# A change to a kernel

A Trainium2 kernel in Tile for eight cores. Each change is traced through the code before it is run; then its result is given, and at the end why.

## The inputs

From the reference program:

~~~python
kernel_name = 'mk_adaln_d2_jaxref_r8_d7e0b1'
~~~

The reference program's inputs, by name, type and shape, before any split over the cores:

~~~text
L0_attn_x: bfloat16 [1, 2048, 128]
L0_attn_W_q: bfloat16 [128, 128]
L0_attn_W_dkv: bfloat16 [128, 32]
L0_attn_W_uk: bfloat16 [32, 128]
L0_attn_W_uv: bfloat16 [32, 128]
L0_attn_W_o: bfloat16 [128, 128]
L0_attn_ln_gamma: bfloat16 [32]
L0_attn_ln_beta: bfloat16 [32]
L0_ffn_Wr: bfloat16 [8, 128]
L0_ffn_W1: bfloat16 [8, 128, 512]
L0_ffn_W2: bfloat16 [8, 512, 128]
L0_c: bfloat16 [1, 128]
L0_wmod: bfloat16 [128, 768]
L1_attn_Wq: bfloat16 [16, 8, 8]
L1_attn_Wk: bfloat16 [16, 8, 8]
L1_attn_Wv: bfloat16 [16, 8, 8]
L1_attn_Wo: bfloat16 [128, 128]
L1_ffn_gate_w: bfloat16 [8, 128]
L1_ffn_expert_gate: bfloat16 [8, 352, 128]
L1_ffn_expert_up: bfloat16 [8, 352, 128]
L1_ffn_expert_down: bfloat16 [8, 128, 352]
L1_ffn_shared_gate: bfloat16 [352, 128]
L1_ffn_shared_up: bfloat16 [352, 128]
L1_ffn_shared_down: bfloat16 [128, 352]
L1_c: bfloat16 [1, 128]
L1_wmod: bfloat16 [128, 768]
~~~

## The kernel

This version passes the check below. Parts that the changes do not touch are left out, as marked.

~~~python
import math
from contextlib import ExitStack, nullcontext
import numpy as np
import concourse.bass as bass
import concourse.tile as tile
from concourse import mybir
FP32 = mybir.dt.float32
FP16 = mybir.dt.float16
BF16 = mybir.dt.bfloat16
U32 = mybir.dt.uint32
I32 = mybir.dt.int32
AF = mybir.ActivationFunctionType
ALU = mybir.AluOpType
AX = mybir.AxisListType
T, D, H, HD, NC = 2048, 128, 16, 8, 8
Q = T // NC
EPS = 1e-5
GROUPS = [list(range(8))]
BIG = -30000.0
ALL = ("core_a", "core_b", "hbm")
def input_shard_spec():
    return {f"L1_ffn_expert_{n}": (ALL, None, None) for n in ("gate", "up", "down")}
def _tables():
    inv = (1.0 / 10000.0 ** (np.arange(4, dtype=np.float32) / np.float32(4))).astype(np.float32)
    s4 = 8.0 ** -0.25
    rope = np.zeros((NC, 128, 2, Q), np.float32)
    amask = np.zeros((NC, 128, 128), np.float16)
    col = np.zeros((NC, 128, 24), np.float32)
# ... lines 29 to 57 left out
    thr = np.tile(512.0 * np.arange(9, dtype=np.float32)[None], (128, 1))
    iota8 = np.tile(np.arange(8, dtype=np.float32)[None], (128, 1))
    tri = (np.arange(128)[:, None] < np.arange(128)[None, :]).astype(np.float32)
    misc = np.concatenate([bd, thr, iota8, tri, np.eye(128, dtype=np.float32)], axis=1)
    return rope, amask, col, bmask.reshape(128, 64), misc
def kernel(tc, ins, outs):
# ... lines 64 to 71 left out
    V, S, G, PE = nc.vector, nc.scalar, nc.gpsimd, nc.tensor
    pid = nc.sync.partition_id()
    with ExitStack() as st:
        wp = st.enter_context(tc.tile_pool(name="w", bufs=1))
        sp = st.enter_context(tc.tile_pool(name="s", bufs=2))
        def wt(shape, dt, name):
            return wp.tile(shape, dt, name=name)
# ... lines 79 to 91 left out
        misc = wt([128, 16 + 9 + 8 + 128 + 128], FP32, "misc")
        nc.scalar.dma_start(out=misc[:], in_=misc_d[:, :])
        bd, thr, iota8 = misc[:, 0:16], misc[:, 16:25], misc[:, 25:33]
        tri, idf = misc[:, 33:161], misc[:, 161:289]
# ... lines 96 to 99 left out
        lng = wt([32, 2], BF16, "lng")
# ... lines 101 to 104 left out
        col = wt([128, 24], FP32, "col")
        nc.sync.dma_start(out=col[:], in_=col_d[:, :, :][bass.ds(pid, 1)].rearrange("o p f -> (o p) f"))
        rope = wt([128, 2, Q], FP32, "rope")
        nc.sync.dma_start(out=rope[:], in_=rope_d[:, :, :, :][bass.ds(pid, 1)].rearrange("o p a f -> (o p) a f"))
        wq = wt([128, 128], BF16, "wq")
# ... lines 110 to 112 left out
        raw = {}
        for n in ("gate", "up"):
            ra = wt([128, 2, 2, 128], BF16, f"raw_{n}a")
            rb = wt([96, 2, 128], BF16, f"raw_{n}b")
            raw[n] = (ra, rb)
        rdn = wt([128, 2, 352], BF16, "raw_down")
        for j, pre in ((1, "expert"), (0, "shared")):
            for n in ("gate", "up", "down"):
                src = ins[f"L1_ffn_{pre}_{n}"]
                src = src[0] if j else src[:, :]
                if n == "down":
                    nc.sync.dma_start(out=rdn[:, j], in_=src)
                else:
                    nc.sync.dma_start(out=raw[n][0][:, j], in_=src[0:256, :].rearrange("(c p) d -> p c d", p=128))
                    nc.sync.dma_start(out=raw[n][1][:, j], in_=src[256:352, :])
        am = wt([128, 128], FP16, "am")
        nc.sync.dma_start(out=am[:], in_=amask_d[:, :, :][bass.ds(pid, 1)].rearrange("o p f -> (o p) f"))
        bm = wt([128, 2, 32], FP16, "bm")
        nc.sync.dma_start(out=bm[:], in_=bmask_d[:, :].rearrange("p (a b) -> p a b", a=2))
        id16 = wt([128, 128], FP16, "id16")
        nc.sync.dma_start(out=id16[:], in_=id16_d[:, :])
        wo = [wt([128, 128], BF16, f"wo{l}") for l in range(2)]
        nc.sync.dma_start(out=wo[0][:], in_=ins["L0_attn_W_o"][:, :])
        nc.sync.dma_start(out=wo[1][:], in_=ins["L1_attn_Wo"][:, :])
        wqkv1 = wt([128, 3, 8], BF16, "wqkv1")
        for j, n in enumerate("qkv"):
            nc.sync.dma_start(out=wqkv1[:, j], in_=ins[f"L1_attn_W{n}"][:, :, :].rearrange("h d e -> (h d) e"))
        rt = [wt([8, 128], BF16, f"rt{l}") for l in range(2)]
        nc.sync.dma_start(out=rt[0][:], in_=ins["L0_ffn_Wr"][:, :])
        nc.sync.dma_start(out=rt[1][:], in_=ins["L1_ffn_gate_w"][:, :])
        w1 = wt([128, 8, 512], BF16, "w1")
        w2 = wt([128, 8, 4, 128], BF16, "w2")
        def load_ffn0():
            V.tensor_copy(w1[0:1, 0, 0:1], kvf[0:1, 1, 0:1])
            V.tensor_copy(w1[0:1, 4, 0:1], kvf[0:1, 1, 0:1])
            for e in range(0, 8, 2):
                V.tensor_copy(w2[0:1, e, 0, 0:1], kvf[0:1, 1, 0:1])
            for hh in range(2):
                es = slice(4 * hh, 4 * hh + 4)
                nc.sync.dma_start(out=w1[:, es], in_=ins["L0_ffn_W1"][es].rearrange("e d f -> d e f"))
            for hh in range(4):
                es = slice(2 * hh, 2 * hh + 2)
                nc.sync.dma_start(out=w2[:, es], in_=ins["L0_ffn_W2"][es].rearrange("e (c p) d -> p e c d", p=128))
        econst = wt([128, 16], FP32, "econst")
        nhalf = wt([128, 2], FP32, "nhalf")
        G.memset(nhalf[:], -0.5)
        G.memset(econst[:], math.e)
        idb_t = wt([128, 128], BF16, "idb")
        idb = idb_t[:]
        okcnt = wt([1, 1], I32, "okcnt")
        junk = wt([128, 2], FP32, "junk")
        bq = wt([128, 128], FP16, "bq")
        ones32 = wt([128, 128], FP32, "ones32")
        m16 = [wt([128, 2, 128], FP16, f"m16_{i}") for i in range(4)]
        vv = wt([128, 16, 16, 9], BF16, "vv")
        pts = [wt([128, 16, 2, Q], BF16, f"pt{i}") for i in range(2)]
        def padded(src, name):
            dst = wt([src.shape[0], 2, 2, 8, 16], BF16, name)
            G.memset(dst[:], 0.0)
            sv = src[:].rearrange("p (f h d) -> p f h d", f=2, h=8)
            G.tensor_copy(dst[:, 0, :, :, 0:8], sv)
            G.tensor_copy(dst[:, 1, :, :, 0:4], sv[:, :, :, 4:8])
            G.tensor_copy(dst[:, 1, :, :, 4:8], sv[:, :, :, 0:4])
            return dst
        def fills():
            for i in range(4):
                G.memset(m16[i][:], 0.0)
            G.memset(vv[:, :, :, 8:9], 1.0)
            for i in range(2):
                for p in range(8):
                    lo = 128 * (p // 4)
                    if 32 * p > lo:
                        G.memset(pts[i][:, 2 * p : 2 * p + 2, :, lo : 32 * p], 0.0)
            G.memset(bq[:], 0.0)
            G.tensor_copy(bq[:, 0:16], bm[:, 0, 0:16])
            G.memset(ones32[:], 1.0)
        def silu_cols(l, pool):
            c32 = sp.tile([128, 4], FP32, name="c32")
            V.tensor_copy(c32[:, 0:1], cvec[:, l : l + 1])
            S.activation(c32[:, 1:2], c32[:, 0:1], AF.Exp, scale=-1.0)
            V.tensor_scalar(c32[:, 2:3], c32[:, 1:2], 1.0, None, ALU.add)
            V.reciprocal(c32[:, 3:4], c32[:, 2:3])
            cs = wt([128, 128], FP16, f"cs{l}")
            V.tensor_scalar(cs[:], c32[:, 0:1].to_broadcast([128, 128]), c32[:, 3:4], None, ALU.mult)
            mc = wt([128, 4], FP32, f"mc{l}")
            gr = wt([128, 2, 128], FP32, f"gr{l}")
            ps = pool.tile([128, 512], FP32, name="ps_m", tag="misc")
            for j, k in enumerate((0, 1, 3, 4)):
                PE.matmul(ps[:, j : j + 1], wmod[l][:, 128 * k : 128 * k + 128], cs[:, 0:1], start=True, stop=True)
            V.tensor_copy(mc[:], ps[:, 0:4])
            V.tensor_scalar(mc[:, 1:4:2], mc[:, 1:4:2], 1.0, None, ALU.add)
            return mc, lambda: gates(l, cs, gr, pool)
        def gates(l, cs, gr, pool):
            ps = pool.tile([128, 512], FP32, name="ps_g", tag="misc")
            for j, k in enumerate((2, 5)):
                PE.matmul(ps[:, 128 + 128 * j : 256 + 128 * j], cs[:], wmod[l][:, 128 * k : 128 * k + 128], start=True, stop=True)
            graw = sp.tile([128, 2, 128], FP32, name="graw")
            V.tensor_copy(graw[:], ps[:, 128:384].rearrange("p (a b) -> p a b", a=2))
            sg = sp.tile([128, 2, 128], FP32, name="sgn")
            V.tensor_scalar(sg[:], graw[:], 0.0, 2.0, ALU.is_ge, ALU.mult)
            ng = sp.tile([128, 2, 128], FP32, name="nabs")
            V.tensor_scalar(ng[:], graw[:], -1.0, None, ALU.mult)
            V.tensor_tensor(ng[:], ng[:], graw[:], ALU.max)
            V.tensor_scalar(ng[:], ng[:], 0.25, None, ALU.max)
            V.scalar_tensor_tensor(gr[:], sg[:], -1.0, ng[:], ALU.add, ALU.mult)
            woa = wt([128, 128], FP16, f"woa{l}")
            V.tensor_tensor(woa[:], wo[l][:], gr[:, 0], ALU.mult)
            return gr, woa
        def norm(src, name):
            n, f = src.shape[1], src.shape[2]
            bs = sp.tile([128, 2, 6], FP32, name="bs")
            mv = sp.tile([128, 2, 2], FP32, name="mv")
            for t in range(n):
                V.bn_stats(bs[:, t], src[:, t])
                V.bn_aggr(mv[:, t], bs[:, t])
            rs = sp.tile([128, 2], FP32, name="rs")
            G.tensor_scalar(rs[:], mv[:, :, 1], EPS, None, ALU.add)
            G.tensor_tensor(rs[:], rs[:], nhalf[:], ALU.pow)
            xn = sp.tile([128, n, f], FP32, name=name)
            for t in range(n):
                V.tensor_scalar(xn[:, t], src[:, t], mv[:, t, 0:1], rs[:, t : t + 1], ALU.subtract, ALU.mult)
            return xn
        def ht(xn, mc, j, pool, want32=False, tag1="misc", tag2="misc", hfirst=False, **kw):
            ps = [pool.tile([128, 512], FP32, name="ps_t0", tag=tag1, **(kw if tag1 == tag2 else {})), pool.tile([128, 512], FP32, name="ps_t1", tag=tag2, **kw)]
            h = sp.tile([128, Q], FP16, name="hT")
            h32 = sp.tile([128, Q], FP32, name="hT32") if want32 else None
            half = [slice(128 * t, 128 * t + 128) for t in range(2)]
            for t in range(2):
                PE.transpose(ps[t][:, 0:128], xn[:, t], idf)
            bias, scale = mc[:, j : j + 1], mc[:, j + 1 : j + 2]
            if hfirst:
                for out in (h, h32):
                    S.activation(out[:, half[0]], ps[0][:, 0:128], AF.Identity, bias=bias, scale=scale)
                    V.tensor_scalar(out[:, half[1]], ps[1][:, 0:128], scale, bias, ALU.mult, ALU.add)
            elif want32:
                for t in range(2):
                    S.activation(h[:, half[t]], ps[t][:, 0:128], AF.Identity, bias=bias, scale=scale)
                    V.tensor_scalar(h32[:, half[1 - t]], ps[1 - t][:, 0:128], scale, bias, ALU.mult, ALU.add)
            else:
                S.activation(h[:, half[0]], ps[0][:, 0:128], AF.Identity, bias=bias, scale=scale)
                V.tensor_scalar(h[:, half[1]], ps[1][:, 0:128], scale, bias, ALU.mult, ALU.add)
            return h, h32
        kv = wt([128, 3, 8, Q], FP16, "kv")
        kvf = kv[:].rearrange("p h r f -> p h (r f)")
        def perm(ap):
            return ap.rearrange("p (i b) -> p b i", b=16)
        def unp(ap):
            return ap.rearrange("p (b i) -> p b i", i=16)
        def gather(kmine, vmine):
            with tc.collective(replica_groups=GROUPS, shared_outs=[kv[:]], sems=3) as cc:
                srcs = (kmine[:, 0], vmine[:], kmine[:, 1])
                for sem, slot, src in zip(cc.sems, (0, 2, 1), srcs):
                    cc.remote_dma_broadcast_einops(kv[:, slot], src, remote_sem=sem, repeat="R p f -> S p R f")
                for sem, slot in zip(cc.sems, (0, 2, 1)):
                    cc.wait_inc(sem, 16, acquire=[kv[:, slot]])
        def heat(ps, n):
            for _ in range(n):
                PE.matmul(ps, idb, w1[:, 0, 0:256], start=True, stop=True, skip_group_check=True)
        def attention(qm, woa, xres, xname, sub=False, warm=None):
            with tc.tile_pool(name="ps_s", bufs=3, space=bass.MemoryType.PSUM) as pss, tc.tile_pool(
                name="ps_a", bufs=1, space=bass.MemoryType.PSUM
            ) as psa:
                acc = psa.tile([128, 2, 16, 9], FP32, name="acc")
                groups = [(f, i, sd) for f in range(2) for sd in range(2) for i in range(2)]
                qe = {}
                def fill(f, sd, unit, q_ap):
                    ps = pss.tile([128, 2, 512], FP32, name="S")
# ... lines 280 to 304 left out
                def run(*gens):
                    live = list(gens)
                    while live:
                        live = [x for x in live if next(x, 0) is None]
                mxa = {}
                def mfill(n, unit):
                    f, i, sd = groups[n]
                    return fill(f, sd, unit, qm[:, f, i])
                def efill(n, unit):
                    f, i, sd = groups[n]
                    return fill(f, sd, unit, qe[n])
                def mstep(n, unit, views, via_act):
                    for p, ps in zip(unit, views):
                        if p == 0:
                            mxa[n] = sp.tile([128, 2, 2, Q], FP16, name="mx")
                            S.activation(mxa[n][:], ps, AF.Copy)
                            continue
                        a = mxa[n][:, :, :, 32 * p : Q]
                        if via_act and p < 4:
                            cp = sp.tile([128, 2, 2, Q], FP16, name="mcp")
                            S.activation(cp[:, :, :, 32 * p : Q], ps, AF.Copy)
                            ps = cp[:, :, :, 32 * p : Q]
                        V.tensor_tensor(a, ps, a, ALU.max)
                mfs = {}
                def mf_a(n):
                    mfs[n] = mm = sp.tile([128, 2, Q], FP16, name="mm")
                    V.tensor_tensor(mm[:], mxa[n][:, :, 0], mxa[n][:, :, 1], ALU.max)
                def mf_b(n):
                    f, i, sd = groups[n]
                    mm = mfs[n]
                    tp = psa.tile([128, 2, 2, 128], FP16, name="tp")
                    for g in range(2):
                        for t in range(2):
                            PE.transpose(tp[:, t, g], mm[:, g, 128 * t : 128 * t + 128], id16[:])
                    V.tensor_reduce(
                        m16[2 * sd + i][:].rearrange("p t (g c) -> p t g c", g=4)[:, :, 2 * sd : 2 * sd + 2, 16 * i + 8], tp[:], AX.X, ALU.max, negate=True
                    )
                def mf_d(n):
                    f, i, sd = groups[n]
                    tq = psa.tile([128, 2, 2, 128], FP16, name="tp")
                    for t in range(2):
                        PE.transpose(tq[:, 0, t], m16[2 * sd + i][:, t], id16[:])
                    qe[n] = sp.tile([128, Q], FP16, name="qe", bufs=3)
                    V.tensor_tensor(qe[n][:].rearrange("p (t q) -> p t q", t=2), tq[:, 0], qm[:, f, i].rearrange("p (t q) -> p t q", t=2), ALU.add)
                def estep(n, unit, views):
                    pt = pts[n % 2]
                    for p, ps in zip(unit, views):
                        S.activation(pt[:, 2 * p : 2 * p + 2, :, 32 * p : Q].rearrange("p e g q -> p g e q"), ps, AF.Exp)
# ... lines 353 to 370 left out
                def load_vv():
                    for bq in range(2):
                        tp = pss.tile([128, 2, 512], FP32, name="S")[:].rearrange("p a b -> p (a b)").bitcast(FP16)
                        for bb in range(8):
                            b = 8 * bq + bb
                            PE.transpose(tp[:, 128 * bb : 128 * bb + 128], kvf[:, 2, bass.ds(b, 128, 16)], id16[:])
                        src = tp[:, 0:1024].rearrange("p (b h d) -> p b h d", b=8, h=16)
                        S.activation(vv[:, 8 * bq : 8 * bq + 8, :, 0:8], src, AF.Copy)
                def vv_piece(j):
                    tp = psa.tile([128, 2, 2, 128], FP16, name="tp")[:].rearrange("p a b c -> p (a b) c")
                    for bb in range(4):
                        PE.transpose(tp[:, bb], kvf[:, 2, bass.ds(4 * j + bb, 128, 16)], id16[:])
                    V.tensor_copy(vv[:, 4 * j : 4 * j + 4, :, 0:8], tp.rearrange("p b (h d) -> p b h d", h=16))
                def mfirst(*ns):
                    f, _, sd = groups[ns[0]]
                    ps = pss.tile([128, 2, 512], FP32, name="S")
# ... lines 387 to 431 left out
                    def quota(k, es):
                        done[es] = done.get(es, 0) + 1
                        return done[es] <= 2
# ... lines 435 to 457 left out
                with tc.manual_schedule():
                    hs = pss.tile([128, 2, 512], FP32, name="S")[:, 0, 0:256]
                    if sub:
                        okv = sp.tile([128, 2, 2, 16], FP32, name="okv")
                        V.tensor_scalar(okv[:, 0], acc[:, :, :, 8], 1e30, None, ALU.is_le)
                        V.tensor_scalar(okv[:, 1], acc[:, :, :, 8], 1e-25, None, ALU.is_ge)
                        okr = sp.tile([128, 1], FP32, name="okr")
                        V.tensor_reduce(okr[:], okv[:].rearrange("p a t h -> p (a t h)"), AX.X, ALU.min)
                        okp = psa.tile([128, 2, 2, 128], FP16, name="tp")[:].rearrange("p a b c -> p (a b c)").bitcast(FP32)
                        PE.matmul(okp[0:1, 0:1], okr[:], ones32[:, 0:1], start=True, stop=True)
                        V.tensor_copy(okcnt[:], okp[0:1, 0:1])
                    li = sp.tile([128, 2, 16], FP32, name="li")
                    V.reciprocal(li[:], acc[:, :, :, 8])
                    o = sp.tile([128, 2, 16, 8], FP16, name="o")
# ... lines 472 to 474 left out
                    tp = psa.tile([128, 2, 2, 128], FP16, name="tp")
                    for t in range(2):
                        PE.transpose(tp[:, 0, t], o[:, t].rearrange("p h d -> p (h d)"), id16[:])
                    ot = sp.tile([128, 2, 128], FP16, name="ot")
                    V.tensor_copy(ot[:], tp[:, 0])
                    heat(hs, 2)
                    ps = pss.tile([128, 2, 512], FP32, name="S")
# ... lines 482 to 485 left out
                return xo
        def mask_q(qr, qm):
            for i in range(2):
                V.tensor_scalar(qm[:, :, i], qr[:], col[:, i : i + 1], None, ALU.mult)
        def top2(lg, name, then=None):
            mx = sp.tile([128, 2, 8], FP32, name="t2v")
            ix = sp.tile([128, 2, 8], U32, name="t2i")
            for t in range(2):
                V.max(mx[:, t], lg[:, t])
            if then is not None:
                then(mx)
            for t in range(2):
                V.max_index(ix[:, t], mx[:, t], lg[:, t])
            ixf = sp.tile([128, 2, 8], FP32, name="t2f")
            V.tensor_copy(ixf[:], ix[:])
            oh = sp.tile([128, 2, 2, 8], FP32, name=name)
            V.tensor_tensor(
                oh[:],
                iota8.unsqueeze(1).unsqueeze(1).to_broadcast([128, 2, 2, 8]),
                ixf[:].rearrange("p t k -> p k t")[:, 0:2].unsqueeze(3).to_broadcast([128, 2, 2, 8]),
                ALU.is_equal,
            )
            return oh, mx
        def router_w(l, pool):
            r16 = sp.tile([8, 128], FP32, name="r32")
            V.tensor_copy(r16[:], rt[l][:])
            ps = pool.tile([128, 512], FP32, name="ps_r", tag="misc")
            PE.transpose(ps[:, 0:8], r16[:], idf[0:8, 0:8])
            rT = wt([128, 8], FP32, f"rT{l}")
            V.tensor_copy(rT[:], ps[:, 0:8])
            return rT
        wsh = wt([128, 3, 384], FP16, "wsh")
        wmy = wt([128, 3, 384], FP16, "wmy")
        wex = wt([128, 8, 3, 384], FP16, "wex")
        def expert_weights(pw):
            for dst in (wsh, wmy):
                G.memset(dst[:, 0:2, 352:384], 0.0)
                G.memset(dst[:, 2, 256:384], 0.0)
            for j, dst in ((1, wmy), (0, wsh)):
                for k, n in enumerate(("gate", "up")):
                    ra, rb = raw[n]
                    ps = pw.tile([128, 1024], BF16, name="wtp", tag="wtp")
                    for c in range(2):
                        PE.transpose(ps[:, 128 * c : 128 * c + 128], ra[:, j, c], idb)
                    PE.transpose(ps[:, 256:352], rb[:, j], idb[0:96, 0:96])
                    S.activation(dst[:, k, 0:352], ps[:, 0:352], AF.Copy)
                ps = pw.tile([128, 1024], BF16, name="wtp", tag="wtp")
                for c in range(3):
                    w = 128 if c < 2 else 96
                    PE.transpose(ps[0:w, 128 * c : 128 * c + 128], rdn[:, j, 128 * c : 128 * c + w], idb)
                V.tensor_tensor(
                    dst[:, 2, 0:256].rearrange("p (c d) -> p c d", c=2),
                    ps[:, 0:256].rearrange("p (c d) -> p c d", c=2),
                    gr1[:, 1].unsqueeze(1).to_broadcast([128, 2, 128]),
                    ALU.mult,
                )
                V.tensor_tensor(dst[0:96, 2, 256:384], ps[0:96, 256:384], gr1[0:96, 1], ALU.mult)
        with tc.tile_pool(name="ps0", bufs=2, space=bass.MemoryType.PSUM) as p0:
            xn = norm(x[:], "xn")
            wka = padded(wuk, "wka")
            mc0, rest0 = silu_cols(0, p0)
            h, _ = ht(xn, mc0, 0, p0)
            pl = p0.tile([128, 512], FP32, name="pl", tag="misc")
            for t in range(2):
                PE.matmul(pl[:, 32 * t : 32 * t + 32], h[:, 128 * t : 128 * t + 128], wdkv[:], start=True, stop=True)
            lat = sp.tile([128, 2, 32], FP32, name="lat")
            V.tensor_copy(lat[:], pl[:, 0:64].rearrange("p (t f) -> p t f", t=2))
            latn = norm(lat[:], "latn")
            plt = p0.tile([128, 512], FP32, name="plt", tag="misc")
            for t in range(2):
                PE.transpose(plt[0:32, 128 * t : 128 * t + 128], latn[:, t], idf)
            lng32 = sp.tile([32, 2], FP32, name="lng32")
            V.tensor_copy(lng32[:], lng[:])
            latT = sp.tile([32, Q], FP16, name="latT")
            V.tensor_scalar(latT[:], plt[0:32, 0:Q], lng32[:, 0:1], lng32[:, 1:2], ALU.mult, ALU.add)
            def rope_proj(wa, src, out, addc):
                t1 = sp.tile([128, 2, Q], FP32, name="rp1")
                t2 = sp.tile([128, 2, Q], FP32, name="rp2")
                for a, tt in ((0, t1), (1, t2)):
                    pk = p0.tile([128, 512], FP32, name="pk", tag="misc")
                    for f in range(2):
                        PE.matmul(
                            pk[:, Q * f : Q * f + Q], wa[:, a, f].rearrange("p h d -> p (h d)"), src[:], start=True, stop=True
                        )
                    V.tensor_tensor(
                        tt[:],
                        pk[:].rearrange("p (f q) -> p f q", f=2),
                        rope[:, a].unsqueeze(1).to_broadcast([128, 2, Q]),
                        ALU.mult,
                    )
                if addc is None:
                    V.tensor_tensor(out[:], t1[:], t2[:], ALU.add)
                else:
                    for f in range(2):
                        V.scalar_tensor_tensor(perm(out[:, f]), unp(t1[:, f]), addc, unp(t2[:, f]), ALU.add, ALU.add)
            kmine = wt([128, 2, Q], FP16, "kmine")
            rope_proj(wka, latT, kmine, col[:, 4:5])
            pv = p0.tile([128, 512], FP32, name="pv", tag="misc")
            PE.matmul(pv[:, 0:Q], wuv[:], latT[:], start=True, stop=True)
            vmine = wt([128, Q], FP16, "vmine")
            S.activation(perm(vmine[:]), unp(pv[:, 0:Q]), AF.Copy)
            gather(kmine, vmine)
            load_ffn0()
            qr = sp.tile([128, 2, Q], FP16, name="qr")
            wqa = padded(wq, "wqa")
            rope_proj(wqa, h, qr, None)
            qm = wt([128, 2, 2, Q], FP16, "qm")
            mask_q(qr, qm)
            fills()
            V.tensor_copy(idb_t[:], idf)
            mc1, rest1 = silu_cols(1, p0)
            gr1, woa1 = rest1()
            expert_weights(p0)
            gr0, woa0 = rest0()
            rT0 = router_w(0, p0)
            rT1 = router_w(1, p0)
        w2g = wt([128, 8, 4, 128], FP16, "w2g")
        wbd = wt([128, 3, 2, 8, 16], BF16, "wbd")
        G.memset(wbd[:], 0.0)
        for j in range(3):
            for f in range(2):
                G.tensor_tensor(
                    wbd[:, j, f, :, 0:8],
                    wqkv1[:, j].unsqueeze(1).to_broadcast([128, 8, 8]),
                    bd[:, 8 * f : 8 * f + 8].unsqueeze(2).to_broadcast([128, 8, 8]),
                    ALU.mult,
                )
        with tc.collective(replica_groups=GROUPS, shared_outs=[wex[:]], sems=1) as cc:
            cc.remote_dma_broadcast_einops(wex[:], wmy[:], remote_sem=cc.sems[0], repeat="R p k f -> S p R k f")
            cc.wait_inc(cc.sems[0], 16, acquire=[wex[:]])
        wvb = wt([128, 16, 8], BF16, "wvb")
        G.tensor_copy(wvb[:], wbd[:, 2, :, :, 0:8].rearrange("p f h d -> p (f h) d"))
        for e in range(8):
            G.tensor_tensor(w2g[:, e], w2[:, e], gr0[:, 1].unsqueeze(1).to_broadcast([128, 4, 128]), ALU.mult)
        x1 = attention(qm, woa0, x, "x1", warm=AF.Gelu)
        gT = {}
        with tc.tile_pool(name="ps1", bufs=1, space=bass.MemoryType.PSUM) as p1:
            oha = wt([128, 8, 2, 8], FP32, "oha")
            yps = [p1.tile([128, 2, 2, 128], FP32, name=f"yp{j}") for j in range(4)]
            hs = yps[3][:, 0].rearrange("p t d -> p (t d)")
            with tc.manual_schedule():
                xn = norm(x1[:], "xn")
                heat(hs, 14)
                h, h32 = ht(xn, mc0, 2, p1, want32=True, tag2="hp", bufs=3)
                heat(hs, 5)
            wgt = sp.tile([128, 2, 2], FP32, name="wgt")
            acts = {}
            def l0_up(e):
                acts[e] = sp.tile([128, 4, Q], BF16, name="act0", bufs=3)
                for cpair in range(2):
                    hp = p1.tile([128, 512], FP32, name="hp", bufs=3)
                    for c2 in range(2):
                        c = 2 * cpair + c2
                        PE.matmul(hp[:, Q * c2 : Q * c2 + Q], w1[:, e, 128 * c : 128 * c + 128], h[:], start=True, stop=True)
                    S.activation(acts[e][:, 2 * cpair : 2 * cpair + 2], hp[:].rearrange("p (c q) -> p c q", c=2), AF.Gelu)
            def l0_down(e):
                for t in range(2):
                    for c in range(4):
                        PE.matmul(
                            yps[e // 2][:, e % 2, t],
                            acts[e][:, c, 128 * t : 128 * t + 128],
                            w2g[:, e, c],
                            start=(e % 2 == 0 and t == 0 and c == 0),
                            stop=(c == 3),
                            skip_group_check=True,
                        )
            def route():
                lgp = p1.tile([128, 512], FP32, name="lgp", tag="misc")
                for t in range(2):
                    PE.matmul(lgp[:, 8 * t : 8 * t + 8], h32[:, 128 * t : 128 * t + 128], rT0[:], start=True, stop=True)
                lg = sp.tile([128, 2, 8], FP32, name="lg")
                V.tensor_copy(lg[:], lgp[:, 0:16].rearrange("p (t e) -> p t e", t=2))
                oh, mx = top2(lg, "oh0")
                ohs = sp.tile([128, 2, 8], FP32, name="ohs")
                V.tensor_tensor(ohs[:], oh[:, 0], oh[:, 1], ALU.add)
                with tc.collective(replica_groups=GROUPS, shared_outs=[oha[:]], sems=1) as cc:
                    cc.remote_dma_broadcast_einops(
                        oha[:].rearrange("p r t e -> p r (t e)"),
                        ohs[:].rearrange("p t e -> p (t e)"),
                        remote_sem=cc.sems[0],
                        repeat="R p f -> S p R f",
                    )
                    cc.wait_inc(cc.sems[0], 16, acquire=[oha[:]])
                dv = sp.tile([128, 2], FP32, name="dv")
                V.tensor_tensor(dv[:], mx[:, :, 1], mx[:, :, 0], ALU.subtract)
                G.tensor_tensor(dv[:], econst[:, 0:2], dv[:], ALU.pow)
                ds1 = sp.tile([128, 2], FP32, name="ds1")
                V.tensor_scalar(ds1[:], dv[:], 1.0, None, ALU.add)
                V.reciprocal(wgt[:, 0], ds1[:])
                V.tensor_tensor(wgt[:, 1], wgt[:, 0], dv[:], ALU.mult)
                return oh
            def positions(oh):
                tot = sp.tile([128, 2, 8], FP32, name="tot")
                V.tensor_reduce(tot[:], oha[:].rearrange("p r t e -> p t e r"), AX.X, ALU.add)
                les = sp.tile([128, 8, 2, 8], FP32, name="les")
# ... lines 681 to 686 left out
                lsum = sp.tile([128, 2, 8], FP32, name="lsum")
                V.tensor_reduce(lsum[:], les[:].rearrange("p r t e -> p t e r"), AX.X, ALU.add)
                rk = p1.tile([128, 512], FP32, name="rk", tag="misc")
# ... lines 690 to 692 left out
                cn = sp.tile([128, 8, 2], FP32, name="cn")
                V.tensor_copy(cn[:], rk[:, 32:48].rearrange("p (t e) -> p e t", t=2))
                rp = sp.tile([128, 2, 8], FP32, name="rp")
                V.tensor_tensor(rp[:], rk[:, 0:16].rearrange("p (t e) -> p t e", t=2), lsum[:], ALU.add)
                sc = sp.tile([128, 8, 2], FP32, name="scn")
# ... lines 698 to 701 left out
                pm = sp.tile([128, 2, 2, 8], FP32, name="pm")
                V.tensor_tensor(pm[:], rp[:].unsqueeze(1).to_broadcast([128, 2, 2, 8]), oh[:], ALU.mult)
                pos = sp.tile([128, 4], FP32, name="pos")
                V.tensor_reduce(pos[:], pm[:].rearrange("p k t e -> p (k t) e"), AX.X, ALU.add)
                ge = sp.tile([128, 4, 9], FP32, name="ge")
# ... lines 707 to 709 left out
                dd = sp.tile([128, 2, 2, 8], FP32, name="dd")
# ... lines 711 to 713 left out
                cw = sp.tile([128, 2, 8], FP32, name="cw")
# ... lines 715 to 717 left out
            def l0_add(j, cw):
                for e in (2 * j, 2 * j + 1):
                    for t in range(2):
                        V.scalar_tensor_tensor(
                            x2[:, t], yps[j][:, e % 2, t], cw[:, t, e : e + 1], (x1 if e == 0 else x2)[:, t], ALU.mult, ALU.add
                        )
# ... lines 724 to 739 left out
        with tc.tile_pool(name="ps2", bufs=2, space=bass.MemoryType.PSUM) as p2:
            xn = norm(x2[:], "xn")
            h, _ = ht(xn, mc1, 0, p2)
            pk = p2.tile([128, 512], FP32, name="pk1", tag="misc")
# ... lines 744 to 747 left out
            pv = p2.tile([128, 512], FP32, name="pv1", tag="misc")
# ... lines 749 to 751 left out
            pq = p2.tile([128, 512], FP32, name="pq1", tag="misc")
            for f in range(2):
                PE.matmul(pq[:, Q * f : Q * f + Q], wbd[:, 0, f].rearrange("p h d -> p (h d)"), h[:], start=True, stop=True)
            qr = sp.tile([128, 2, Q], FP16, name="qr")
# ... lines 756 to 758 left out
        def tail(sub, xname):
            x3 = attention(qm, woa1, x2, xname, sub=sub, warm=AF.Silu)
            with tc.tile_pool(name="ps3", bufs=1, space=bass.MemoryType.PSUM) as p3:
                with tc.manual_schedule():
                    hs = p3.tile([128, 6, Q], FP32, name="gu", bufs=2)[:, 0]
# ... lines 764 to 767 left out
                lg = sp.tile([128, 2, 8], FP32, name="lg")
                cw = sp.tile([128, 2, 9], FP32, name="cw1")
                ex = sp.tile([128, 2, 8], FP32, name="ex")
                yacc = [None, None]
                acts, ups, sgs = {}, {}, {}
                def weights(e):
                    return wsh[:] if e == 0 else wex[:, e - 1]
                def l1_gate(e):
                    w = weights(e)
                    sgs[e] = sp.tile([128, 3, Q], BF16, name="sg1")
                    gu = p3.tile([128, 6, Q], FP32, name="gu", bufs=2)
                    gp, ups[e] = gu[:, 0:3], gu[:, 3:6]
                    up = ups[e]
                    for k, dst in ((0, gp), (1, up)):
                        for c in range(3):
                            PE.matmul(dst[:, c], w[:, k, 128 * c : 128 * c + 128], h[:], start=True, stop=True, skip_group_check=True)
                    S.activation(sgs[e][:], gp, AF.Silu)
                def l1_mul(e):
                    acts[e] = sp.tile([128, 3, Q], BF16, name="act1", bufs=4)
                    V.tensor_tensor(acts[e][:], ups[e], sgs[e][:], ALU.mult)
                yps = {}
                def l1_down(e):
                    w = weights(e)
                    yps[e] = [p3.tile([128, 512], FP32, name="yp1", bufs=2)[:, 0:128] for _ in range(2)]
                    for t in range(2):
                        for c in range(3):
                            PE.matmul(
# ... lines 795 to 798 left out
                                stop=(c == 2),
                                skip_group_check=True,
                            )
                def l1_add(e):
                    for t in range(2):
                        ny = fin[:, t] if e == 8 else sp.tile([128, 128], FP32, name=f"ya{t}")[:]
                        if e == 0:
                            V.tensor_tensor(ny, yps[e][t], x3[:, t], ALU.add)
                        elif t == 1 and e < 7:
                            sc = sp.tile([128, 128], FP32, name="ysc")
                            S.activation(sc[:], yps[e][t], AF.Copy, scale=cw[:, t, e : e + 1])
                            G.tensor_tensor(ny, sc[:], yacc[t], ALU.add)
                        else:
                            V.scalar_tensor_tensor(ny, yps[e][t], cw[:, t, e : e + 1], yacc[t], ALU.mult, ALU.add)
                        yacc[t] = ny
                def logits():
                    lgp = p3.tile([128, 512], FP32, name="lgp", tag="yp1", bufs=2)
                    for t in range(2):
                        PE.matmul(lgp[:, 8 * t : 8 * t + 8], h32[:, 128 * t : 128 * t + 128], rT1[:], start=True, stop=True)
                    return lgp
                def route_a(lgp):
                    V.tensor_copy(lg[:], lgp[:, 0:16].rearrange("p (t e) -> p t e", t=2))
                    th = sp.tile([128, 2, 8], FP32, name="th")
                    def exps(mx):
                        V.tensor_tensor(ex[:], lg[:], mx[:, :, 0:1].to_broadcast([128, 2, 8]), ALU.subtract)
                        S.activation(th[:], ex[:], AF.Tanh, scale=0.5)
                    oh, _ = top2(lg, "oh1", exps)
                    V.tensor_tensor(oh[:, 0], oh[:, 0], oh[:, 1], ALU.add)
                    return oh, th
                def route_b(oh, th):
                    num = sp.tile([128, 2, 8], FP32, name="num")
                    V.tensor_scalar(num[:], th[:], 1.0, None, ALU.add)
                    V.tensor_scalar(th[:], th[:], -1.0, 1.0, ALU.mult, ALU.add)
                    V.reciprocal(th[:], th[:])
                    V.tensor_tensor(ex[:], num[:], th[:], ALU.mult)
                    sm = sp.tile([128, 2], FP32, name="sm")
                    V.tensor_tensor(num[:], oh[:, 0], ex[:], ALU.mult)
                    V.tensor_reduce(sm[:], ex[:], AX.X, ALU.add)
                    tw = sp.tile([128, 2], FP32, name="tw")
                    V.tensor_reduce(tw[:], num[:], AX.X, ALU.add)
                    V.scalar_tensor_tensor(tw[:], sm[:], 1e-20, tw[:], ALU.mult, ALU.add)
                    V.reciprocal(tw[:], tw[:])
                    V.tensor_tensor(cw[:, :, 1:9], num[:], tw[:].unsqueeze(2).to_broadcast([128, 2, 8]), ALU.mult)
# ... lines 842 to 870 left out
~~~

## The check

Each version is built for the chip and then run in the instruction-level simulator with its race detector on. The run must end, and the outputs must be finite and agree with the reference within bounds. A version can fail by a data race, a semaphore race, a deadlock, NaN or inf, wrong values, a read of memory that it has not written, or a refusal by the build. The simulator fills memory that was never written with NaN and refuses most reads of bytes that still belong to an earlier tile. Tile gives a tile its slot at its first write; tiles of one tag take their slots in the order in which the code first writes them, while other ready work may be reordered; a deadlock over slots is found when the kernel is built.

## Change 1, to the kernel above

~~~diff
--- before.py
+++ after.py
@@ -137,16 +137,16 @@
         wqkv1 = wt([128, 3, 8], BF16, "wqkv1")
         for j, n in enumerate("qkv"):
             nc.sync.dma_start(out=wqkv1[:, j], in_=ins[f"L1_attn_W{n}"][:, :, :].rearrange("h d e -> (h d) e"))
-        rt = [wt([8, 128], BF16, f"rt{l}") for l in range(2)]
-        nc.sync.dma_start(out=rt[0][:], in_=ins["L0_ffn_Wr"][:, :])
-        nc.sync.dma_start(out=rt[1][:], in_=ins["L1_ffn_gate_w"][:, :])
+        rt = wt([128, 2, 8], BF16, "rt")
+        nc.sync.dma_start(out=rt[:, 0], in_=ins["L0_ffn_Wr"][:, :].rearrange("e d -> d e"))
+        nc.sync.dma_start(out=rt[:, 1], in_=ins["L1_ffn_gate_w"][:, :].rearrange("e d -> d e"))
         w1 = wt([128, 8, 512], BF16, "w1")
         w2 = wt([128, 8, 4, 128], BF16, "w2")
         def load_ffn0():
-            V.tensor_copy(w1[0:1, 0, 0:1], kvf[0:1, 1, 0:1])
-            V.tensor_copy(w1[0:1, 4, 0:1], kvf[0:1, 1, 0:1])
+            G.tensor_copy(w1[0:1, 0, 0:1], kvf[0:1, 1, 0:1])
+            G.tensor_copy(w1[0:1, 4, 0:1], kvf[0:1, 1, 0:1])
             for e in range(0, 8, 2):
-                V.tensor_copy(w2[0:1, e, 0, 0:1], kvf[0:1, 1, 0:1])
+                G.tensor_copy(w2[0:1, e, 0, 0:1], kvf[0:1, 1, 0:1])
             for hh in range(2):
                 es = slice(4 * hh, 4 * hh + 4)
                 nc.sync.dma_start(out=w1[:, es], in_=ins["L0_ffn_W1"][es].rearrange("e d f -> d e f"))
@@ -174,51 +174,60 @@
             G.tensor_copy(dst[:, 1, :, :, 0:4], sv[:, :, :, 4:8])
             G.tensor_copy(dst[:, 1, :, :, 4:8], sv[:, :, :, 0:4])
             return dst
-        def fills():
+        def fills_a():
             for i in range(4):
                 G.memset(m16[i][:], 0.0)
+            G.memset(bq[:], 0.0)
+            G.memset(ones32[:], 1.0)
+        def fills_b():
+            G.tensor_copy(bq[:, 0:16], bm[:, 0, 0:16])
             G.memset(vv[:, :, :, 8:9], 1.0)
             for i in range(2):
                 for p in range(8):
                     lo = 128 * (p // 4)
                     if 32 * p > lo:
                         G.memset(pts[i][:, 2 * p : 2 * p + 2, :, lo : 32 * p], 0.0)
-            G.memset(bq[:], 0.0)
-            G.tensor_copy(bq[:, 0:16], bm[:, 0, 0:16])
-            G.memset(ones32[:], 1.0)
-        def silu_cols(l, pool):
-            c32 = sp.tile([128, 4], FP32, name="c32")
+        def silu_a(l):
+            c32 = sp.tile([128, 4], FP32, name=f"c32{l}")
             V.tensor_copy(c32[:, 0:1], cvec[:, l : l + 1])
             S.activation(c32[:, 1:2], c32[:, 0:1], AF.Exp, scale=-1.0)
+            return c32
+        def silu_b(l, c32):
             V.tensor_scalar(c32[:, 2:3], c32[:, 1:2], 1.0, None, ALU.add)
             V.reciprocal(c32[:, 3:4], c32[:, 2:3])
             cs = wt([128, 128], FP16, f"cs{l}")
             V.tensor_scalar(cs[:], c32[:, 0:1].to_broadcast([128, 128]), c32[:, 3:4], None, ALU.mult)
-            mc = wt([128, 4], FP32, f"mc{l}")
-            gr = wt([128, 2, 128], FP32, f"gr{l}")
+            return cs
+        def mods_mm(l, cs, pool):
             ps = pool.tile([128, 512], FP32, name="ps_m", tag="misc")
             for j, k in enumerate((0, 1, 3, 4)):
                 PE.matmul(ps[:, j : j + 1], wmod[l][:, 128 * k : 128 * k + 128], cs[:, 0:1], start=True, stop=True)
+            return ps
+        def mods(l, ps):
+            mc = wt([128, 4], FP32, f"mc{l}")
             V.tensor_copy(mc[:], ps[:, 0:4])
             V.tensor_scalar(mc[:, 1:4:2], mc[:, 1:4:2], 1.0, None, ALU.add)
-            return mc, lambda: gates(l, cs, gr, pool)
-        def gates(l, cs, gr, pool):
+            return mc
+        def gates_mm(l, cs, pool):
             ps = pool.tile([128, 512], FP32, name="ps_g", tag="misc")
             for j, k in enumerate((2, 5)):
                 PE.matmul(ps[:, 128 + 128 * j : 256 + 128 * j], cs[:], wmod[l][:, 128 * k : 128 * k + 128], start=True, stop=True)
-            graw = sp.tile([128, 2, 128], FP32, name="graw")
-            V.tensor_copy(graw[:], ps[:, 128:384].rearrange("p (a b) -> p a b", a=2))
+            graw = wt([128, 2, 128], FP32, f"graw{l}")
+            S.activation(graw[:], ps[:, 128:384].rearrange("p (a b) -> p a b", a=2), AF.Copy)
+            return graw
+        def gates(l, graw):
+            gr = wt([128, 2, 128], FP32, f"gr{l}")
             sg = sp.tile([128, 2, 128], FP32, name="sgn")
-            V.tensor_scalar(sg[:], graw[:], 0.0, 2.0, ALU.is_ge, ALU.mult)
+            G.tensor_scalar(sg[:], graw[:], 0.0, 2.0, ALU.is_ge, ALU.mult)
+            G.tensor_scalar(sg[:], sg[:], -1.0, None, ALU.add)
             ng = sp.tile([128, 2, 128], FP32, name="nabs")
-            V.tensor_scalar(ng[:], graw[:], -1.0, None, ALU.mult)
-            V.tensor_tensor(ng[:], ng[:], graw[:], ALU.max)
-            V.tensor_scalar(ng[:], ng[:], 0.25, None, ALU.max)
-            V.scalar_tensor_tensor(gr[:], sg[:], -1.0, ng[:], ALU.add, ALU.mult)
+            G.tensor_tensor(ng[:], sg[:], graw[:], ALU.mult)
+            G.tensor_scalar(ng[:], ng[:], 0.25, None, ALU.max)
+            G.tensor_tensor(gr[:], sg[:], ng[:], ALU.mult)
             woa = wt([128, 128], FP16, f"woa{l}")
-            V.tensor_tensor(woa[:], wo[l][:], gr[:, 0], ALU.mult)
+            G.tensor_tensor(woa[:], wo[l][:], gr[:, 0], ALU.mult)
             return gr, woa
-        def norm(src, name):
+        def norm(src, name, mid=None):
             n, f = src.shape[1], src.shape[2]
             bs = sp.tile([128, 2, 6], FP32, name="bs")
             mv = sp.tile([128, 2, 2], FP32, name="mv")
@@ -228,6 +237,8 @@
             rs = sp.tile([128, 2], FP32, name="rs")
             G.tensor_scalar(rs[:], mv[:, :, 1], EPS, None, ALU.add)
             G.tensor_tensor(rs[:], rs[:], nhalf[:], ALU.pow)
+            if mid is not None:
+                mid()
             xn = sp.tile([128, n, f], FP32, name=name)
             for t in range(n):
                 V.tensor_scalar(xn[:, t], src[:, t], mv[:, t, 0:1], rs[:, t : t + 1], ALU.subtract, ALU.mult)
@@ -506,100 +517,99 @@
                 ALU.is_equal,
             )
             return oh, mx
-        def router_w(l, pool):
-            r16 = sp.tile([8, 128], FP32, name="r32")
-            V.tensor_copy(r16[:], rt[l][:])
-            ps = pool.tile([128, 512], FP32, name="ps_r", tag="misc")
-            PE.transpose(ps[:, 0:8], r16[:], idf[0:8, 0:8])
-            rT = wt([128, 8], FP32, f"rT{l}")
-            V.tensor_copy(rT[:], ps[:, 0:8])
-            return rT
         wsh = wt([128, 3, 384], FP16, "wsh")
         wmy = wt([128, 3, 384], FP16, "wmy")
         wex = wt([128, 8, 3, 384], FP16, "wex")
-        def expert_weights(pw):
+        def expert_weights(pw, j, dst):
+            for k, n in enumerate(("gate", "up")):
+                ra, rb = raw[n]
+                ps = pw.tile([128, 1024], BF16, name="wtp", tag="wtp")
+                for c in range(2):
+                    PE.transpose(ps[:, 128 * c : 128 * c + 128], ra[:, j, c], idb)
+                PE.transpose(ps[:, 256:352], rb[:, j], idb[0:96, 0:96])
+                S.activation(dst[:, k, 0:352], ps[:, 0:352], AF.Copy)
+            ps = pw.tile([128, 1024], BF16, name="wtp", tag="wtp")
+            for c in range(3):
+                w = 128 if c < 2 else 96
+                PE.transpose(ps[0:w, 128 * c : 128 * c + 128], rdn[:, j, 128 * c : 128 * c + w], idb)
+            S.activation(dst[:, 2, 0:256], ps[:, 0:256], AF.Copy)
+            S.activation(dst[0:96, 2, 256:384], ps[0:96, 256:384], AF.Copy)
+        def expert_gate(dst, gr):
+            for c in range(3):
+                w = 128 if c < 2 else 96
+                v = dst[0:w, 2, 128 * c : 128 * c + 128]
+                G.tensor_tensor(v, v, gr[0:w, 1], ALU.mult)
+        with tc.tile_pool(name="ps0", bufs=2, space=bass.MemoryType.PSUM) as p0, tc.manual_schedule():
+            fills_a()
+            c32 = [silu_a(0)]
             for dst in (wsh, wmy):
                 G.memset(dst[:, 0:2, 352:384], 0.0)
-                G.memset(dst[:, 2, 256:384], 0.0)
-            for j, dst in ((1, wmy), (0, wsh)):
-                for k, n in enumerate(("gate", "up")):
-                    ra, rb = raw[n]
-                    ps = pw.tile([128, 1024], BF16, name="wtp", tag="wtp")
-                    for c in range(2):
-                        PE.transpose(ps[:, 128 * c : 128 * c + 128], ra[:, j, c], idb)
-                    PE.transpose(ps[:, 256:352], rb[:, j], idb[0:96, 0:96])
-                    S.activation(dst[:, k, 0:352], ps[:, 0:352], AF.Copy)
-                ps = pw.tile([128, 1024], BF16, name="wtp", tag="wtp")
-                for c in range(3):
-                    w = 128 if c < 2 else 96
-                    PE.transpose(ps[0:w, 128 * c : 128 * c + 128], rdn[:, j, 128 * c : 128 * c + w], idb)
-                V.tensor_tensor(
-                    dst[:, 2, 0:256].rearrange("p (c d) -> p c d", c=2),
-                    ps[:, 0:256].rearrange("p (c d) -> p c d", c=2),
-                    gr1[:, 1].unsqueeze(1).to_broadcast([128, 2, 128]),
-                    ALU.mult,
-                )
-                V.tensor_tensor(dst[0:96, 2, 256:384], ps[0:96, 256:384], gr1[0:96, 1], ALU.mult)
-        with tc.tile_pool(name="ps0", bufs=2, space=bass.MemoryType.PSUM) as p0:
-            xn = norm(x[:], "xn")
+                G.memset(dst[96:128, 2, 256:384], 0.0)
+            V.tensor_copy(idb_t[:], idf)
+            css, psm = [], []
+            def mid():
+                css.append(silu_b(0, c32[0]))
+                psm.append(mods_mm(0, css[0], p0))
+                c32.append(silu_a(1))
+            xn = norm(x[:], "xn", mid)
+            mc0 = mods(0, psm[0])
             wka = padded(wuk, "wka")
-            mc0, rest0 = silu_cols(0, p0)
             h, _ = ht(xn, mc0, 0, p0)
             pl = p0.tile([128, 512], FP32, name="pl", tag="misc")
             for t in range(2):
                 PE.matmul(pl[:, 32 * t : 32 * t + 32], h[:, 128 * t : 128 * t + 128], wdkv[:], start=True, stop=True)
             lat = sp.tile([128, 2, 32], FP32, name="lat")
             V.tensor_copy(lat[:], pl[:, 0:64].rearrange("p (t f) -> p t f", t=2))
-            latn = norm(lat[:], "latn")
+            lng32 = sp.tile([32, 2], FP32, name="lng32")
+            def mid2():
+                V.tensor_copy(lng32[:], lng[:])
+                css.append(silu_b(1, c32[1]))
+            latn = norm(lat[:], "latn", mid2)
+            wqa = padded(wq, "wqa")
             plt = p0.tile([128, 512], FP32, name="plt", tag="misc")
             for t in range(2):
                 PE.transpose(plt[0:32, 128 * t : 128 * t + 128], latn[:, t], idf)
-            lng32 = sp.tile([32, 2], FP32, name="lng32")
-            V.tensor_copy(lng32[:], lng[:])
             latT = sp.tile([32, Q], FP16, name="latT")
             V.tensor_scalar(latT[:], plt[0:32, 0:Q], lng32[:, 0:1], lng32[:, 1:2], ALU.mult, ALU.add)
-            def rope_proj(wa, src, out, addc):
+            expert_weights(p0, 1, wmy)
+            def rope_proj(wa, src, f, out, addc):
+                pk = p0.tile([128, 512], FP32, name="pk", tag="misc")
+                for a in range(2):
+                    PE.matmul(pk[:, Q * a : Q * a + Q], wa[:, a, f].rearrange("p h d -> p (h d)"), src[:], start=True, stop=True)
                 t1 = sp.tile([128, 2, Q], FP32, name="rp1")
-                t2 = sp.tile([128, 2, Q], FP32, name="rp2")
-                for a, tt in ((0, t1), (1, t2)):
-                    pk = p0.tile([128, 512], FP32, name="pk", tag="misc")
-                    for f in range(2):
-                        PE.matmul(
-                            pk[:, Q * f : Q * f + Q], wa[:, a, f].rearrange("p h d -> p (h d)"), src[:], start=True, stop=True
-                        )
-                    V.tensor_tensor(
-                        tt[:],
-                        pk[:].rearrange("p (f q) -> p f q", f=2),
-                        rope[:, a].unsqueeze(1).to_broadcast([128, 2, Q]),
-                        ALU.mult,
-                    )
+                V.tensor_tensor(t1[:], pk[:].rearrange("p (a q) -> p a q", a=2), rope[:], ALU.mult)
                 if addc is None:
-                    V.tensor_tensor(out[:], t1[:], t2[:], ALU.add)
+                    V.tensor_tensor(out, t1[:, 0], t1[:, 1], ALU.add)
                 else:
-                    for f in range(2):
-                        V.scalar_tensor_tensor(perm(out[:, f]), unp(t1[:, f]), addc, unp(t2[:, f]), ALU.add, ALU.add)
+                    V.scalar_tensor_tensor(perm(out), unp(t1[:, 0]), addc, unp(t1[:, 1]), ALU.add, ALU.add)
             kmine = wt([128, 2, Q], FP16, "kmine")
-            rope_proj(wka, latT, kmine, col[:, 4:5])
+            vmine = wt([128, Q], FP16, "vmine")
+            rope_proj(wka, latT, 0, kmine[:, 0], col[:, 4:5])
             pv = p0.tile([128, 512], FP32, name="pv", tag="misc")
             PE.matmul(pv[:, 0:Q], wuv[:], latT[:], start=True, stop=True)
-            vmine = wt([128, Q], FP16, "vmine")
             S.activation(perm(vmine[:]), unp(pv[:, 0:Q]), AF.Copy)
+            rope_proj(wka, latT, 1, kmine[:, 1], col[:, 4:5])
             gather(kmine, vmine)
-            load_ffn0()
             qr = sp.tile([128, 2, Q], FP16, name="qr")
-            wqa = padded(wq, "wqa")
-            rope_proj(wqa, h, qr, None)
             qm = wt([128, 2, 2, Q], FP16, "qm")
-            mask_q(qr, qm)
-            fills()
-            V.tensor_copy(idb_t[:], idf)
-            mc1, rest1 = silu_cols(1, p0)
-            gr1, woa1 = rest1()
-            expert_weights(p0)
-            gr0, woa0 = rest0()
-            rT0 = router_w(0, p0)
-            rT1 = router_w(1, p0)
+            for f in range(2):
+                rope_proj(wqa, h, f, qr[:, f], None)
+                for i in range(2):
+                    V.tensor_scalar(qm[:, f, i], qr[:, f], col[:, i : i + 1], None, ALU.mult)
+            expert_weights(p0, 0, wsh)
+            psm.append(mods_mm(1, css[1], p0))
+            graw1 = gates_mm(1, css[1], p0)
+            graw0 = gates_mm(0, css[0], p0)
+            mc1 = mods(1, psm[1])
+            fills_b()
+            gr1, woa1 = gates(1, graw1)
+            expert_gate(wmy, gr1)
+            expert_gate(wsh, gr1)
+            gr0, woa0 = gates(0, graw0)
         w2g = wt([128, 8, 4, 128], FP16, "w2g")
+        rT = wt([128, 2, 8], FP32, "rT")
+        G.tensor_copy(rT[:], rt[:])
+        rT0, rT1 = rT[:, 0], rT[:, 1]
         wbd = wt([128, 3, 2, 8, 16], BF16, "wbd")
         G.memset(wbd[:], 0.0)
         for j in range(3):
@@ -613,6 +623,7 @@
         with tc.collective(replica_groups=GROUPS, shared_outs=[wex[:]], sems=1) as cc:
             cc.remote_dma_broadcast_einops(wex[:], wmy[:], remote_sem=cc.sems[0], repeat="R p k f -> S p R k f")
             cc.wait_inc(cc.sems[0], 16, acquire=[wex[:]])
+        load_ffn0()
         wvb = wt([128, 16, 8], BF16, "wvb")
         G.tensor_copy(wvb[:], wbd[:, 2, :, :, 0:8].rearrange("p f h d -> p (f h) d"))
         for e in range(8):
@@ -652,7 +663,7 @@
             def route():
                 lgp = p1.tile([128, 512], FP32, name="lgp", tag="misc")
                 for t in range(2):
-                    PE.matmul(lgp[:, 8 * t : 8 * t + 8], h32[:, 128 * t : 128 * t + 128], rT0[:], start=True, stop=True)
+                    PE.matmul(lgp[:, 8 * t : 8 * t + 8], h32[:, 128 * t : 128 * t + 128], rT0, start=True, stop=True)
                 lg = sp.tile([128, 2, 8], FP32, name="lg")
                 V.tensor_copy(lg[:], lgp[:, 0:16].rearrange("p (t e) -> p t e", t=2))
                 oh, mx = top2(lg, "oh0")
@@ -814,7 +825,7 @@
                 def logits():
                     lgp = p3.tile([128, 512], FP32, name="lgp", tag="yp1", bufs=2)
                     for t in range(2):
-                        PE.matmul(lgp[:, 8 * t : 8 * t + 8], h32[:, 128 * t : 128 * t + 128], rT1[:], start=True, stop=True)
+                        PE.matmul(lgp[:, 8 * t : 8 * t + 8], h32[:, 128 * t : 128 * t + 128], rT1, start=True, stop=True)
                     return lgp
                 def route_a(lgp):
                     V.tensor_copy(lg[:], lgp[:, 0:16].rearrange("p (t e) -> p t e", t=2))
~~~

### Trace

1. The hunks, in order.
   - a) `rt` becomes `[128, 2, 8]` BF16, loaded with "e d -> d e". The corner copies of `load_ffn0` move from V to G.
   - b) `fills` splits into `fills_a` and `fills_b`. `silu_cols` splits into `silu_a`, `silu_b`, `mods_mm` and `mods`. `gates_mm` evacuates through ACT and `gates` moves to G. `norm` gains a `mid` hook.
   - c) `router_w` goes. `expert_weights` copies the down weights ungated, and `expert_gate` multiplies later on G. The whole `ps0` block runs under `manual_schedule`. `rope_proj` works per `f` with one `pk`. `rT` comes from a G copy.
   - d) `load_ffn0` moves after the `wex` collective.
   - e) `rT0` and `rT1` are now APs in two matmuls.

2. Hunk a, shapes. `ins["L0_ffn_Wr"]` was loaded into `[8, 128]`, so "e d -> d e" gives `[128, 8]`, matching `rt[:, 0]`. The last source dimension steps 128 elements, so each element is its own descriptor. That is 1024 per DMA, 64 per engine with k = 8 or 16 doubled at most. The Trainium skill's DMA page puts the HWDGE limit at 65,535 per engine and calls this pattern slow, not illegal. `G.tensor_copy(rT[:], rt[:])` casts to FP32 the same values that the removed transpose gave. `rT[:, 0]` is `[128, 8]`, the earlier shape of `rT0[:]`.

3. Hunk b, gates arithmetic. `sg` = 2·(graw ≥ 0), then −1, so ±1. `ng` = sg·graw = |graw|, then max 0.25. `gr` = sg·ng. The old code had (sg − 1)·max(|graw|, 0.25), which is the same. At graw = −0.1 both give −0.25; at 0 both give +0.25. Does G touch PSUM here? `graw` is an SBUF tile written by `S.activation(graw[:], ps[...], AF.Copy)`; `wo[l]`, `gr` and `sg` are SBUF as well. GpSimd stays out of PSUM.

4. Fills. `bq` is memset in `fills_a` and its 16 columns copied in `fills_b`, so the copy follows the zero. `m16`, `ones32`, `vv` column 8 and the `pts` corners are all still written before `attention`. Nothing is dropped.

5. The `mid` hooks. For `x`: `silu_a(0)` writes `c32[0]` columns 0 and 1. `norm` issues its statistics, then `mid` runs `silu_b(0)` (reads columns 0 and 1, writes 2 and 3, then `cs0`), `mods_mm` and `silu_a(1)`. The names `c320` and `c321` are separate tags, so neither displaces the other. `mid2` writes `lng32` before `latT` reads it, and `css[1]` before `mods_mm(1, ...)`. Lists: `psm[0]` is appended in `mid`, before `mods(0, psm[0])`; `psm[1]` before `mods(1, psm[1])`. Every index exists when read.

6. Expert weights. Columns 352:384 of slots 0 and 1 are zeroed, and 0:352 are written by ACT. In slot 2, 0:256 is written on 128 rows, 256:384 on rows 0:96 by ACT and on rows 96:128 by the memset. That covers everything that the `wex` broadcast reads. The last PSUM read is `ps[0:96, 256:384]`, whose transpose writes 96 rows. `expert_gate` runs over c = 0, 1, 2 with widths 128, 128, 96, in place with equal patterns, and multiplies by `gr[0:w, 1]`, the old factor. One extra FP16 rounding is at most about 5e-4 relative. Bank `wtp`: 1024 BF16 = 2048 bytes, one bank. `idb` is written by V near the top, before its first transpose.

7. `rope_proj`. For each `f`, `pk[:, Q*a ...]` holds a = 0, 1 in 512 columns, one bank, and `rope[:]` is `[128, 2, Q]` in the same a order. The sum `t1[:, 0] + t1[:, 1]` equals the old t1 + t2 for that `f`. `perm(kmine[:, 0])` gets a 2-D AP of 256 columns, as before. `qm[:, f, i]` matches `mask_q`'s `qm[:, :, i]`. Both halves of `kmine` and `vmine` are complete before `gather`.

8. Slots of tag `misc`, two of them, taken in first-write order: psm0, ps_t0, ps_t1, pl, plt, pk, pv, pk, pk, pk, psm1, ps_g(1), ps_g(0). Each needs one of the two slots free, so all but one of the tiles before it must have been read. For ps_t1, psm0's reader `mods(0)` stands earlier. For plt, ps_t1 was read in `ht`. For the last, psm1 or ps_g(1) must be released, and psm1's reader `V.tensor_copy(mc[:], ps[:, 0:4])` in `mods(1)` stands after `gates_mm(0)` in the code. Is that a cycle?

9. Edges: PE's ps_g(0) matmuls wait for V's copy if they take psm1's slot. That copy waits for the psm1 matmuls, earlier on PE, and for V's earlier work, the `qm` masks, which need pk tiles earlier on PE. V has no instruction between those masks and `mods(1)` that needs ps_g(0). ACT's graw0 copy follows ps_g(0), and nothing before `mods(1)` on V needs it. With order held per engine the graph is acyclic. The printed lines do not show how `manual_schedule` orders engines against each other. This stays the open risk.

10. Correction to step 2: 64 descriptors is for k = 16; with a dimension of 128 on both sides k is 16, so there is no doubling.

11. The `gather` inside the block. Its `wait_inc` counts need only the cores' sends, each of which depends on `kmine` and `vmine`, produced before any wait. Whichever engine holds the wait, no core's send is behind it. The later `wex` send needs G's gates, which need only local data. No cross-core cycle follows.

12. Hunk d. The G corner copies read `kvf[0:1, 1, 0:1]`, acquired in `gather`, and write `w1` and `w2`; the DMAs follow by overlap with those bytes (w1 experts 0 and 4; w2 0, 2, 4, 6), one per DMA. The readers, `w2g` on G, `heat` and the `l0_up` matmuls, stand after `load_ffn0` in the code, so they wait for the data. No reader of `w1` or `w2` lies between the old and the new place.

13. Space: `rp2`, `r32` and the pooled `graw` go, small `graw` and `rT` tiles come; net shrinkage. PSUM in `ps0` is two tags by two banks, four of eight.

14. Weighing: arithmetic, coverage and operand legality hold. The riskiest new access is the ps_g(0) write if it goes into psm1's slot, closed per engine by V's `mods(1)` copy, which has no need of it. A slot deadlock at build is the main alternative. The forecast is a pass.

Verdict before the run: it passes the check (chance of passing: 66 in 100).

### Result

The version passed the check.

## Why change 1 passed

A near version read memory that it had not written, or went out of bounds:

~~~text
concourse.bass_interp.WorkerFailure: Worker process crashed during simulation: 4 (exit code 1)
Worker 4 raised RuntimeError: Attempt to read data for sbuf tensor wmy_180 (id: 48) accessed memory that's partially uninitialized
~~~

From that version to this one:

~~~diff
--- before.py
+++ after.py
@@ -543,4 +543,7 @@
             fills_a()
             c32 = [silu_a(0)]
+            for dst in (wsh, wmy):
+                G.memset(dst[:, 0:2, 352:384], 0.0)
+                G.memset(dst[96:128, 2, 256:384], 0.0)
             V.tensor_copy(idb_t[:], idf)
             css, psm = [], []
~~~

The easiest place to break is `wmy`, because the `wex` broadcast sends `wmy[:]` whole: 128 rows of 3 by 384 columns. ACT does not write all of it. `S.activation(dst[:, k, 0:352], ...)` leaves columns 352:384 of slots 0 and 1, and `S.activation(dst[0:96, 2, 256:384], ...)` leaves rows 96:128 of slot 2. `expert_gate` stays inside the written part, since its last width is 96.

The passing version fills exactly those gaps with `G.memset(dst[:, 0:2, 352:384], 0.0)` and `G.memset(dst[96:128, 2, 256:384], 0.0)`, for both `wsh` and `wmy`. The change rewrote `expert_weights`, whose old body carried such memsets; the passing version keeps them, narrowed to the gaps in slot 2, near the top of the `ps0` block.

The near version differs only by lacking this loop, and its run stopped with "Attempt to read data for sbuf tensor wmy_180 (id: 48) accessed memory that's partially uninitialized". The message names the tensor but not the reading instruction. The reader is likely the broadcast of `wmy[:]`: no earlier printed read of `wmy` goes outside what ACT writes. `wsh` had the same gaps, and its gate and up columns 352:384 are read by the `l1_gate` matmuls; that failure was not run separately.

The rule, that memory never written may as a rule not be read, comes from the check and the message. The coverage comes from the code.

On a chip. No chip run of this version is shown, and a pass in the simulator leaves that open.

The trace in hindsight. The forecast was right. Step 6 decided it: it lists the ACT ranges and both memsets and concludes that they cover "everything that the `wex` broadcast reads".

Step 2 is false in "64 per engine with k = 8 or 16 doubled at most": 1024 elements over k = 16 give 64, over k = 8 give 128. Step 10 withdraws the doubling. The count in step 13 holds: the tags in `ps0` are `misc` and `wtp`, each with two slots of one bank, which is four of eight.

Step 9 left open how `manual_schedule` orders engines; the pass shows that the `misc` slots do not deadlock at build. Step 14 ranked that slot as riskiest, although what failed in the near version was the coverage of `wmy`.

To carry over. When a change moves or rewrites a function that also held memsets, list each partial write of a buffer that is later sent or read whole, and check that the ranges, rows included, still add up to the full tile.
